# A change to a kernel

A Trainium2 kernel in raw Bass. Each change is traced through the code before it is run; then its result is given, and at the end why.

## The inputs

The reference program's inputs, by name, type and shape:

~~~text
L0_attn_x: float32 [8, 512, 128]
L0_attn_Wq: float32 [128, 128]
L0_attn_bq: float32 [128]
L0_attn_Wdown: float32 [128, 32]
L0_attn_bdown: float32 [32]
L0_attn_Wup: float32 [32, 256]
L0_attn_bup: float32 [256]
L0_attn_Wout: float32 [128, 128]
L0_attn_bout: float32 [128]
L0_ffn_ln1_weight: float32 [128]
L0_ffn_ln1_bias: float32 [128]
L0_ffn_ln2_weight: float32 [128]
L0_ffn_ln2_bias: float32 [128]
L0_ffn_qkv_weight: float32 [192, 128]
L0_ffn_proj_weight: float32 [128, 128]
L0_ffn_router_weight: float32 [128, 8]
L0_ffn_moe_w1: float32 [8, 128, 256]
L0_ffn_moe_w2: float32 [8, 256, 128]
~~~

## The kernel

This version passes the check below. Parts that the changes do not touch are left out, as marked.

~~~python
from contextlib import ExitStack
import numpy as np
import concourse.bass as bass
from concourse import mybir
F32 = mybir.dt.float32
BF16 = mybir.dt.bfloat16
U32 = mybir.dt.uint32
ALU = mybir.AluOpType
ACT = mybir.ActivationFunctionType
AX_X = mybir.AxisListType.X
P = 128
S, T, D = 8, 512, 128
TT = T // P
NT = S * TT
H, HD = 16, 8
LAT = 32
G, QH = 4, 4
GW = (QH + 2) * HD
QKV = G * GW
E, FF, TOPK = 8, 256, 2
FH = FF // P
CAP = int(np.ceil(S * T * TOPK / E * 1.25))
CT = CAP // P
SLOTS = E * CAP
HALVES = NT * E // P
EPS = 1e-5
SCALE = float(1.0 / np.sqrt(np.float32(HD)))
NEG = -3.0e38
TURNS = [(kind, int(h), g) for kind, h in ("z0", "z1", "z2", "x0", "z3", "b0", "x1", "b1", "x2", "x3", "b2", "b3") for g in range(2)]
PIECES = [("qkv", h, j) for h in range(TT) for j in reversed(range(S // 2))]
PIECE_BANK, VALUE_BANK, SUM_BANK = 2, 3, 4
PROJ_GROUPS = [(5, 0, 3), (6, 3, 6), (7, 6, 8)]
PQ = D + E
ZQ = QKV + E
PE_PV = [0, 1, 2, 6]
Q_BANK = (2, 3, 2, 5, 3, 5, 3, 5)
V_BANK = (4, 1, 4, 4, 6, 4, 6, 4)
PE_SCORES, SCORE_BANK = 1, (0, 7)
POOL_SCORES = {3: -1, 4: 0, 5: 1, 6: 3}
BANKS = 3
HEAD_BANK, LATE_HEAD_BANK, OUT_BANK = 6, 5, 7
ROW = D + 4
FIRST, SECOND = slice(0, D + 2), slice(2, ROW)
EXPONENTIAL_AFTER = {0: 3, 2: 4, 7: 6}
EXPONENTIAL_WITHIN = {5: 5}
COPY_AFTER = {0: 5, 2: 6}
OUT_AFTER = {0: 1, 2: 2, 3: 3, 6: 4}
POOL_GATES = S - 1
TAIL_BANK, FIRST_TAILS = (0, 1, 2, 3, 7, 0, 1, 2), 5
LAST_TURNED, LAST_OUT = (6, 3), (0, 1)
def build(nc, x, wq, bq, wdown, bdown, wupk, wupv, wout, bout, ln1w, ln1b, ln2w, ln2b,
          wqkv, wproj, wrouter, w1, w2, cos, sin, identf, ones1, tri, allones, rev8, ebase, dump, earlier, out):
    slots_d = nc.dram_tensor("slot_rows", (SLOTS + S * T * TOPK, ROW), F32, kind="Internal").ap()
    expert_d = nc.dram_tensor("expert_rows", (SLOTS + TOPK * CAP, D), F32, kind="Internal").ap()
    with ExitStack() as ctx:
        def sb(name, shape, dt=F32):
            return ctx.enter_context(nc.sbuf_tensor(name, shape, dt))
        def ps(name, shape, dt=F32):
            return ctx.enter_context(nc.psum_tensor(name, shape, dt))
        def sem(name):
            return ctx.enter_context(nc.semaphore(name))
        def room(of, at, *shape):
            n = int(np.prod(shape))
            names = [f"a{k}" for k in range(len(shape))]
            return of[:, at:at + n].rearrange(f"p ({' '.join(names)}) -> p {' '.join(names)}", **dict(zip(names, shape)))
# ... lines 66 to 74 left out
        C = {n: parts[n] if n in parts else sb("c_" + n, sizes[n], BF16 if n in ("tri", "allones", "earlier") else F32) for n in [*first, *later]}
# ... lines 76 to 81 left out
        rows_all = sb("rows_all", [P, TT * S * ROW])
        block_q = room(rows_all, 0, TT, G, S, QH * HD)
        block_kv = sb("block_kv", [P, TT, S, ZQ - D])
        q_copy = room(block_kv[:].rearrange("p a s c -> p (a s c)"), 0, S, 2 * D)
# ... lines 86 to 111 left out
        xeT = room(flat, 2 * CT * ROW, CAP)
        hT = room(flat, 2 * CT * ROW + CAP, FH, CAP)
        ye = room(flat, 2 * CT * ROW + 3 * CAP, 2, CT, D)
        w1_sb = room(flat, 2 * CT * ROW + 5 * CAP, 2, FF)
        w2_sb = room(flat, 2 * CT * ROW + 5 * CAP + 2 * FF, 2, FH, D)
        yg = room(flat, 0, S, TT, TOPK, D)
        aoT = sb("aoT", [P, T])
        def score_pair(s, p):
            return prodA if (s, p) <= (PE_SCORES, 0) else prodC
        def value_pair(s, p):
            return (prodB, prodA)[p] if s < S - 1 else (prodC, prodB)[p]
        def head_bank(s):
            return bank[HEAD_BANK if s < S // 2 else LATE_HEAD_BANK]
        UNIT = S * (S + 1) // 2 * QH * HD
        def from_key(kind, par, t):
            at = (t * S - t * (t - 1) // 2) * QH * HD
            return room(prod, (2 * kind + par) * 2 * UNIT, 2, UNIT)[:, :, at:at + (S - t) * QH * HD]
        grid = 2 * S * S * QH
        sc = score[:].rearrange("p l m -> p (l m)")[:, 0:grid].rearrange("p (l m t) -> p l m t", l=2, t=S)
        sc2 = [score[:].rearrange("p l m -> p (l m)")[:, (1 + i) * grid:(2 + i) * grid].rearrange("p (l m t) -> p l m t", l=2, t=S) for i in range(2)]
        ssum = [hsum[:, i, :].rearrange("p (l m) -> p l m", l=2) for i in range(2)]
        logit = sb("logit", [P, NT, E])
        best = sb("best", [P, TOPK, NT])
        onehot = room(flat, 2048, TOPK, NT, E)
        place = room(flat, 2560, NT, E)
        kept = room(flat, 2816, NT, E)
        placed = room(flat, 3072, TOPK, NT, E)
        tmp1 = sb("tmp1", [P, NT])
        slot = sb("slot", [P, TOPK, NT])
        other = sb("other", [P, TOPK, NT])
        gate = sb("gate", [P, TOPK, NT])
        ebase1 = sb("ebase1", [P, E])
        gate_e, to_e, none_e = sb("gate_e", [P, 2, CT]), sb("to_e", [P, 2, CT]), sb("none_e", [P, 2, CT])
        to_at = sb("to_at", [P, 2, CT], U32)
        tot16 = sb("tot16", [P, NT * E], BF16)
        mask16 = sb("mask16", [P, NT, E], BF16)
        scatter_at = sb("scatter_at", [P, TOPK, NT], U32)
        banks = ps("banks", [P, 8 * T])
        bank = [banks[:, i * T:(i + 1) * T] for i in range(8)]
        smax = bank[VALUE_BANK][:, S * G * HD:S * G * HD + 2 * S * QH].rearrange("p (l m) -> p l m", l=2)
        names = """first_in consts_in filled folds_made scaled_made wz_ready wz_kept lat_ready lat_kept wx_ready wx_kept
            router_made turned_w_kept router_ready router_kept wpx_kept
            moments spread_done dev_done off_done zb_done zb_part xn_done turned turn_kept piece_ready piece_kept ratio_done
            qk_prod qk_score s_max s_diff s_exp s_sum s_rsum v_placed pv_prod pv_ready unit_kept
            proj_ready h1_done proj_read spread2_done dev2_done off2_done z2_done row_of_logits
            route diff_done route_exp mask_done tot_ready tot_kept pos_ready index_done zero_done zero_out zero_rows scattered
            q_ready q_read k_ready k_kept v_ready v_read q_copied pool_made pool_read qk_summed own row_diff row_exp pv_made pv_summed ao_done ao_ready aoT_done attn_ready attn_done
            part_ready part_kept told gate_known to_known
            tail_in tail_sum silu_done gate_done res_done pool_gate pool_res""".split()
        W = {n: sem(n) for n in names}
        x_in = [sem(f"x_in{i}") for i in range(TT)]
        w_in, ye_out, y_out = ([sem(f"{n}{i}") for i in range(2)] for n in ("w_in", "ye_out", "y_out"))
        moe_in = [sem(f"moe_in{i}") for i in range(S)]
        xe_in = [sem(f"xe_in{i}") for i in range(2 * 3)]
        block = ctx.enter_context(nc.Block())
        def wait_past(eng, name, count):
            if count > 0:
                eng.wait_ge(W[name] if isinstance(name, str) else name, count)
        n_first, n_consts = 16 * len(first), 16 * len(later)
        chunks = [(i, min(T, CAP - i)) for i in range(0, CAP, T)]
        assert len(chunks) == 3
        PARTS = 3 + 3 * FH + 3
        def mrow(name, h, end=None):
            return mom[:, rows_of.index(name), h * S:(end or h + 1) * S]
        def turn_of(kind, h, g):
            k = TURNS.index((kind, h, g))
            return k + 1, bank[k % 2]
        def piece_of(kind, i, j):
            k = PIECES.index((kind, i, j))
            return k + 1, bank[piece_bank(k)]
        def piece_bank(k):
            return (PIECE_BANK, SUM_BANK)[k % 2] if k < S else PIECE_BANK
        def bank_free(k):
            return max([i + 1 for i in range(k) if piece_bank(i) == piece_bank(k)], default=0)
        def block_key(h, par, t):
            return block_kv[:, h, t, 2 * par * 2 * HD:2 * (par + 1) * 2 * HD].rearrange("p (l w) -> p l w", l=2)[:, :, 0:HD]
        def block_value(h, par, t):
            return block_kv[:, h, t, 2 * par * 2 * HD:2 * (par + 1) * 2 * HD].rearrange("p (l w) -> p l w", l=2)[:, :, HD:]
        def head_outside(s):
            return s in PE_PV
        def qk_product(eng, dst, s, a, q=None):
            at = slice(a * D, (a + 1) * D)
            if s == PE_SCORES:
                return eng.tensor_tensor(dst.rearrange("p (d h g) -> p d h g", h=H, g=H),
                                         bank[Q_BANK[s]][:, at].rearrange("p (h d) -> p d h", d=HD).unsqueeze(3).broadcast_to([P, HD, H, H]),
                                         k_all[:, s, at].rearrange("p (d g) -> p d g", d=HD).unsqueeze(2).broadcast_to([P, HD, H, H]), ALU.mult)
            return eng.tensor_tensor(dst.rearrange("p (h g d) -> p h g d", h=H, g=H),
                                     (bank[Q_BANK[s]][:, at] if q is None else q).rearrange("p (h d) -> p h d", d=HD).unsqueeze(2).broadcast_to([P, H, H, HD]),
                                     k_all[:, s, at].rearrange("p (g d) -> p g d", d=HD).unsqueeze(1).broadcast_to([P, H, H, HD]), ALU.mult)
        def pv_product(eng, s, a):
            p = score[:, s % 2, a * H * H:(a + 1) * H * H].rearrange("p (h g) -> p h g", g=H)
            v = bank[V_BANK[s]][:, a * D:(a + 1) * D]
            if head_outside(s):
                return eng.tensor_tensor(value_pair(s, a // 2)[:, a % 2, :].rearrange("p (h g d) -> p h g d", g=H, h=H),
                                         p.unsqueeze(3).broadcast_to([P, H, H, HD]),
                                         v.rearrange("p (g d) -> p g d", g=H).unsqueeze(1).broadcast_to([P, H, H, HD]), ALU.mult)
            return eng.tensor_tensor(value_pair(s, a // 2)[:, a % 2, :].rearrange("p (h d g) -> p h d g", g=H, h=H),
                                     p.unsqueeze(2).broadcast_to([P, H, HD, H]),
                                     v.rearrange("p (d g) -> p d g", g=H).unsqueeze(1).broadcast_to([P, H, HD, H]), ALU.mult)
        @block.sync
        def _(sp):
            def load_x(h):
                sp.dma_start(xn_all[:, h], x.rearrange("s (a p) d -> p a s d", p=P)[:, h]).then_inc(x_in[h], 16)
# ... lines 215 to 228 left out
            def load_weights(e):
                sp.dma_start(w1_sb[:, e % 2], w1[e]).then_inc(w_in[e % 2], 16)
                sp.dma_start(w2_sb[:, e % 2], w2[e].rearrange("(f p) d -> p f d", p=P)).then_inc(w_in[e % 2], 16)
            def load_rows(e):
                for q, (at, n) in enumerate(chunks):
                    sp.dma_start(xe[:, e % 2, at // P:(at + n) // P], slots_d[e * CAP + at:e * CAP + at + n, :]
                                 .rearrange("(a p) d -> p a d", p=P)).then_inc(xe_in[3 * (e % 2) + q], 16)
# ... lines 236 to 262 left out
        def _(dve):
            V = nc.vector
# ... lines 265 to 274 left out
            def link(name, ins):
                ins.then_inc(W[name], 1)
                count[name] += 1
                dve.wait_ge(W[name], count[name])
            def rows_seen(h):
                for s in range(S):
                    i = V.bn_stats(stat[:, h * S + s, :], xn_all[:, h, s, :])
                i.then_inc(W["moments"], 1)
                count["moments"] += 1
            def spreads(h, end, mean, dev, done):
                J = slice(h * S, end * S)
                dve.wait_ge(W["moments"], count["moments"])
                even, odd, mean, dev, dif, sq = stat[:, J, 1], stat[:, J, 4], *(mrow(n, h, end) for n in (mean, dev, "dif", "sq"))
                V.tensor_tensor(mean, even, odd, ALU.add)
                V.tensor_tensor(dif, even, odd, ALU.subtract)
                link("moments", V.tensor_tensor(sq, stat[:, J, 2], stat[:, J, 5], ALU.add))
                V.tensor_scalar(mean, mean, 0.5, None, ALU.mult)
                link("moments", V.tensor_tensor(dif, dif, dif, ALU.mult))
                V.scalar_tensor_tensor(dev, dif, float(D // 4), sq, ALU.mult, ALU.add).then_inc(W[done], 1)
            def scales(h, end, nth):
                dve.wait_ge(W["dev_done"], nth)
                at = rows_of.index("inv")
                J = slice(h * S, end * S)
                link("moments", V.reciprocal(mom[:, at:at + 2, J], mom[:, at - 2:at, J]))
                V.tensor_tensor(mrow("ratio", h, end), mrow("inv", h, end), mrow("dev_z", h, end), ALU.mult)
                V.scalar_tensor_tensor(mrow("off", h, end), mrow("mean", h, end), -1.0, mrow("inv", h, end), ALU.mult, ALU.mult)
                V.scalar_tensor_tensor(mrow("off_z", h, end), mrow("mean", h, end), -1.0, mrow("inv_z", h, end), ALU.mult, ALU.mult).then_inc(W["off_done"], 1)
            def twice_normed(h):
                for s in range(S // 2, S):
                    i = V.tensor_scalar(zb[:, h % 2, s, 1:], xn_all[:, h, s, 1:], mrow("mean", h)[:, s:s + 1], mrow("inv_z", h)[:, s:s + 1],
                                        ALU.subtract, ALU.mult)
                i.then_inc(W["zb_done"], 1)
            def normed(h):
                dve.wait_ge(W["zb_part"], h + 1)
                dve.wait_ge(W["zb_done"], h + 1)
                for s in range(S):
                    i = V.tensor_scalar(xn_all[:, h, s, :], xn_all[:, h, s, :], mrow("mean", h)[:, s:s + 1], mrow("inv", h)[:, s:s + 1],
                                        ALU.subtract, ALU.mult)
                i.then_inc(W["xn_done"], 1)
            def fold():
                dve.wait_ge(W["first_in"], n_first)
                V.tensor_scalar(keep[:], C["identf"][:, 0:1], -1.0, 1.0, ALU.mult, ALU.add)
                V.tensor_copy(only0[:, 0:1], C["ln1b"][:])
                V.tensor_scalar(less0, C["identf"][:], C["identf"][:, 0:1], None, ALU.subtract).then_inc(W["folds_made"], 1)
            dve.wait_ge(W["filled"], 2)
            dve.wait_ge(x_in[0], 16)
# ... lines 321 to 323 left out
            scales(0, 1, 1)
            twice_normed(0)
            for h in range(1, TT):
                dve.wait_ge(x_in[h], 16)
                rows_seen(h)
            spreads(1, TT, "mean", "spread", "spread_done")
            normed(0)
            scales(1, TT, 2)
            twice_normed(1)
            def scores_of_unit(u):
                par = u % 2
                wait_past(dve, "s_diff", u)
                wait_past(dve, "pv_prod", u - 1)
                for t in reversed(range(S)):
                    dve.wait_ge(W["qk_prod"], S * u + S - t)
                    i = V.tensor_reduce(sc[:, :, t * QH:, t], from_key(0, par, t).rearrange("p l (m d) -> p l m d", d=HD), AX_X, ALU.add)
                i.then_inc(W["qk_score"], 1)
                dve.wait_ge(W["qk_score"], u + 1)
                dve.wait_ge(W["v_placed"], max(1, (u + 1) // 2))
                V.tensor_reduce(smax, sc, AX_X, ALU.max).then_inc(W["s_max"], 1)
                dve.wait_ge(W["s_max"], u + 1)
                V.tensor_tensor(sc2[par], sc, smax.unsqueeze(3).broadcast_to([P, 2, S * QH, S]), ALU.subtract).then_inc(W["s_diff"], 1)
            def values_of_unit(u):
                h, par = u // 2, u % 2
                dve.wait_ge(W["s_exp"], u + 1)
                wait_past(dve, "unit_kept", u - 1)
                V.tensor_reduce(ssum[par], sc2[par], AX_X, ALU.add).then_inc(W["s_sum"], 1)
                wait_past(dve, "pv_ready", u - 1)
                dve.wait_ge(W["v_placed"], h + 1)
                v = bank[VALUE_BANK][:, 0:S * G * HD].rearrange("p (s g d) -> p s g d", s=S, g=G)
                for t in range(S):
                    i = V.tensor_tensor(from_key(1, par, t).rearrange("p l (m d) -> p l m d", d=HD),
                                        sc2[par][:, :, t * QH:, t].unsqueeze(3).broadcast_to([P, 2, (S - t) * QH, HD]),
                                        v[:, t, 2 * par:2 * par + 2].unsqueeze(2).broadcast_to([P, 2, (S - t) * QH, HD]), ALU.mult)
                i.then_inc(W["pv_prod"], 1)
                dve.wait_ge(W["s_sum"], u + 1)
                V.reciprocal(ssum[par], ssum[par]).then_inc(W["s_rsum"], 1)
            def keep_unit(u):
                h, par = u // 2, u % 2
                dve.wait_ge(W["pv_ready"], u + 1)
                dve.wait_ge(W["s_rsum"], u + 1)
                if u >= 4 and par == 0:
                    dve.wait_ge(W["turned"], turn_of("b", h - 2, 1)[0])
                for l in range(2):
                    at = (2 * par + l) * QH * HD
                    i = V.tensor_tensor(block_out[:, h % 2, :, at:at + QH * HD].rearrange("p s (q d) -> p s q d", d=HD),
                                        bank[SUM_BANK][:, l * S * QH * HD:(l + 1) * S * QH * HD].rearrange("p (s q d) -> p s q d", s=S, q=QH),
                                        ssum[par][:, l].rearrange("p (s q) -> p s q", s=S).unsqueeze(3).broadcast_to([P, S, QH, HD]), ALU.mult)
                i.then_inc(W["unit_kept"], 1)
            def step(ins):
                link("route", ins)
            by_token = lambda v, h, end: v.rearrange("p (s a) e -> p a s e", a=TT)[:, h:end]
            token_row = lambda v, h, end: v.rearrange("p (s a) -> p a s", a=TT)[:, h:end]
            def residual(h):
                dve.wait_ge(W["piece_kept"], piece_of("qkv", h, 0)[0])
                J = slice(h * S, (h + 1) * S)
                V.tensor_tensor(rlog[:, J], block_kv[:, h, :, QKV - D:], mrow("ratio", h).unsqueeze(2).broadcast_to([P, S, E]), ALU.mult).then_inc(W["row_of_logits"], 1)
                for j, (b, lo, hi) in enumerate(PROJ_GROUPS):
                    dve.wait_ge(W["proj_ready"], 3 * h + j + 1)
                    i = V.tensor_tensor(xn_all[:, h, lo:hi, :], bank[b][:, 0:(hi - lo) * PQ].rearrange("p (s c) -> p s c", c=PQ)[:, :, 0:D],
                                        xn_all[:, h, lo:hi, :], ALU.add)
                i.then_inc(W["h1_done"], 1)
                dve.wait_ge(W["row_of_logits"], h + 1)
                for b, lo, hi in PROJ_GROUPS:
                    i = V.tensor_tensor(rlog[:, h * S + lo:h * S + hi], bank[b][:, 0:(hi - lo) * PQ].rearrange("p (s c) -> p s c", c=PQ)[:, :, D:],
                                        rlog[:, h * S + lo:h * S + hi], ALU.add)
                i.then_inc(W["proj_read"], 1)
                dve.wait_ge(W["h1_done"], h + 1)
                rows_seen(h)
            wide = lambda v: v.unsqueeze(2).broadcast_to([P, v.shape[1], E])
            each = lambda v, n: v.unsqueeze(1).broadcast_to([P, n, E])
            def centred(h, end):
                J = slice(h * S, end * S)
                dve.wait_ge(W["router_kept"], 1)
                dve.wait_ge(W["proj_read"], end)
                step(V.tensor_tensor(rtmp[:, J], wide(mrow("mean2", h, end)), each(router[:, 0:E], (end - h) * S), ALU.mult))
                step(V.tensor_tensor(rtmp[:, J], rlog[:, J], rtmp[:, J], ALU.subtract))
            def choices(h, end, nth):
                J, n = slice(h * S, end * S), (end - h) * S
                dve.wait_ge(W["dev2_done"], nth)
                step(V.reciprocal(mrow("inv2", h, end), mrow("dev2", h, end)))
                V.scalar_tensor_tensor(mrow("off2", h, end), mrow("mean2", h, end), -1.0, mrow("inv2", h, end), ALU.mult, ALU.mult).then_inc(W["off2_done"], 1)
                step(V.tensor_tensor(rtmp[:, J], rtmp[:, J], wide(mrow("inv2", h, end)), ALU.mult))
                lg, t8, t1 = logit[:, J], rtmp[:, J], tmp1[:, J]
                step(V.tensor_tensor(lg, rtmp[:, J], each(router[:, E:], n), ALU.add))
                apart = lambda v: v.rearrange("p (a s) e -> p a s e", s=S)
                for k in range(TOPK):
                    hot = by_token(onehot[:, k], h, end)
                    top = mrow("dif" if k == 0 else "sq", h, end)
                    step(V.tensor_reduce(top, lg, AX_X, ALU.max))
                    step(V.tensor_tensor(t8, lg, wide(top), ALU.is_equal))
                    step(V.tensor_tensor(t8, t8, each(C["rev8"][:], n), ALU.mult))
                    step(V.tensor_reduce(t1, t8, AX_X, ALU.max))
                    if k == 0:
                        step(V.tensor_tensor(t8, t8, wide(t1), ALU.is_equal))
                        V.scalar_tensor_tensor(lg, t8, NEG, lg, ALU.mult, ALU.add)
                        step(V.tensor_copy(hot, apart(t8)))
                    else:
                        step(V.tensor_tensor(hot, apart(t8), apart(wide(t1)), ALU.is_equal))
                V.tensor_tensor(by_token(mask16[:], h, end), by_token(onehot[:, 0], h, end), by_token(onehot[:, 1], h, end), ALU.add).then_inc(W["mask_done"], 1)
            scores_of_unit(0)
            for u in range(2 * TT):
# ... lines 426 to 432 left out
            dve.wait_ge(W["consts_in"], n_consts)
            V.tensor_scalar(ebase1[:], C["ebase"][:], 1.0, None, ALU.add)
            residual(TT - 2)
            spreads(0, TT - 1, "mean2", "dev2", "spread2_done")
# ... lines 437 to 466 left out
            behind = placed[:, 0, 0:TOPK * NT // E].rearrange("p n e -> p (n e)").rearrange("p (k n) -> p k n", k=TOPK)
            V.scalar_tensor_tensor(scatter_at[:], slot[:], -1.0, behind, ALU.add, ALU.add).then_inc(W["index_done"], 1)
            def own(ins):
                link("own", ins)
# ... lines 471 to 505 left out
            def totals(s):
                dve.wait_ge(W["row_exp"], s + 1)
                own(V.tensor_reduce(hsum[:, s % 2], rows(score[:, s % 2]), AX_X, ALU.add))
                own(V.reciprocal(hsum[:, s % 2], hsum[:, s % 2]))
# ... lines 510 to 524 left out
            def normalize_last(p):
                at = slice(2 * p * D, 2 * (p + 1) * D)
                V.tensor_tensor(k_all[:, S - 1, at].rearrange("p (m d) -> p m d", d=HD), k_all[:, S - 1, at].rearrange("p (m d) -> p m d", d=HD),
                                hsum[:, (S - 1) % 2, 2 * p * H:2 * (p + 1) * H].unsqueeze(2).broadcast_to([P, 2 * H, HD]), ALU.mult).then_inc(W["ao_done"], 1)
            def normalize(s):
                if s in PE_PV:
                    dve.wait_ge(W["pv_summed"], 2 * PE_PV.index(s) + 2)
                    src = head_bank(s)
                else:
                    src = k_all[:, s]
                V.tensor_tensor(k_all[:, s].rearrange("p (m d) -> p m d", d=HD), src.rearrange("p (m d) -> p m d", d=HD),
                                hsum[:, s % 2].unsqueeze(2).broadcast_to([P, TT * H, HD]), ALU.mult).then_inc(W["ao_done"], 1)
            def gated_last(p):
                at = slice(2 * p * D, 2 * (p + 1) * D)
                dve.wait_ge(W["silu_done"], S)
                dve.wait_ge(W["attn_ready"], S + p)
                V.tensor_tensor(v_all[:, S - 1, at], v_all[:, S - 1, at], bank[LAST_OUT[p]][:, 0:2 * D], ALU.mult).then_inc(W["gate_done"], 1)
                dve.wait_ge(W["gate_done"], p + 1)
                dve.wait_ge(W["tail_in"], 16)
                V.tensor_tensor(xr[:, S - 1, 2 * p:2 * p + 2], xr[:, S - 1, 2 * p:2 * p + 2], v_all[:, S - 1, at].rearrange("p (a d) -> p a d", a=2), ALU.add).then_inc(W["res_done"], 1)
            dve.wait_ge(W["zero_out"], 16 * CT)
            dve.wait_ge(W["zero_rows"], 16 * S)
# ... lines 547 to 568 left out
        def _(pe):
            M = nc.tensor
            def turn(kind, h, g, src):
                k, dst = turn_of(kind, h, g)
                wait_past(pe, "turn_kept", k - 2)
                for a in range(TT):
                    i = M.transpose(dst[:, a * P:(a + 1) * P], src[:, g * TT + a, :], C["identf"][:])
                i.then_inc(W["turned"], 1)
            pe.wait_ge(W["first_in"], n_first)
# ... lines 578 to 583 left out
            def turn_twice_normed(h):
                pe.wait_ge(W["zb_part"], h + 1)
                pe.wait_ge(W["zb_done"], min(h + 1, 2))
                for g in range(2):
                    turn("z", h, g, zb[:, h % 2])
            def project_rows(h, pieces):
                for j in pieces:
                    k, dst = piece_of("qkv", h, j)
                    pe.wait_ge(W["turn_kept"], turn_of("z", h, j // 2)[0])
                    wait_past(pe, "piece_kept", bank_free(k - 1))
                    for i in range(2):
                        m = M.matmul(dst[:, i * ZQ:(i + 1) * ZQ], zT[:, h % 2, (2 * j + i) * P:(2 * j + i + 1) * P], wz[:], start=True, stop=True)
                    m.then_inc(W["piece_ready"], 1)
# ... lines 597 to 599 left out
            turn_twice_normed(1)
            project_rows(1, (3, 2, 1, 0))
            turn_twice_normed(2)
            project_rows(2, (3, 2))
            pe.wait_ge(W["consts_in"], n_consts)
            M.matmul(bank[5][0:LAT, 0:D], C["wdown"][:], less0, start=True, stop=True)
            M.transpose(bank[5][:, D:2 * D], C["wproj"][:], C["identf"][:]).then_inc(W["lat_ready"], 1)
            M.matmul(bank[6][:, 0:D], less0, C["wq"][:], start=True, stop=False)
            M.matmul(bank[6][:, 0:D], C["identf"][0:1, :], C["bq"][:], start=False, stop=True)
            pe.wait_ge(W["lat_kept"], 1)
            M.matmul(bank[6][:, D:2 * D], m33[:], C["wupk"][:], start=True, stop=True)
            M.matmul(bank[6][:, 2 * D:3 * D], m33[:], C["wupv"][:], start=True, stop=True).then_inc(W["wx_ready"], 1)
            pe.wait_ge(W["router_made"], 1)
            M.matmul(bank[7][:, 0:E], spread2, C["wrouter"][:], start=True, stop=True)
            M.matmul(bank[7][:, E:2 * E], spread2b, C["wrouter"][:], start=True, stop=True)
            pe.wait_ge(W["turned_w_kept"], 1)
            M.matmul(bank[7][:, 2 * E:3 * E], wprojT, router_s, start=True, stop=True).then_inc(W["router_ready"], 1)
            def turn_normed(h):
                pe.wait_ge(W["xn_done"], h + 1)
                for g in range(2):
                    turn("x", h, g, xn_all[:, h])
            def value_sums(u):
                par = u % 2
                pe.wait_ge(W["piece_kept"], S)
                pe.wait_ge(W["pv_prod"], u + 1)
                wait_past(pe, "unit_kept", u)
                total = bank[SUM_BANK].rearrange("p (l m d) -> p l m d", l=2, d=HD)
                for t in range(S):
                    i = M.matmul(total[:, :, t * QH:, :], C["identf"][:], from_key(1, par, t).rearrange("p l (m d) -> p l m d", d=HD),
                                 start=(t == 0), stop=(t == S - 1))
                i.then_inc(W["pv_ready"], 1)
            def turn_block(h):
                pe.wait_ge(W["unit_kept"], 2 * h + 2)
                for g in range(2):
                    turn("b", h, g, block_out[:, h % 2])
            def project_block(h):
                if h == 0:
                    pe.wait_ge(W["wpx_kept"], 1)
                    pe.wait_ge(W["wx_kept"], 1)
                wait_past(pe, "proj_read", h)
                wait_past(pe, "h1_done", h)
                for b, lo, hi in PROJ_GROUPS:
                    pe.wait_ge(W["turn_kept"], turn_of("b", h, 0 if hi <= TT else 1)[0])
                    for s in range(lo, hi):
                        i = M.matmul(bank[b][:, (s - lo) * PQ:(s - lo + 1) * PQ], bT[:, s * P:(s + 1) * P], wpx, start=True, stop=True)
                    i.then_inc(W["proj_ready"], 1)
            def project_heads(s, dst, block):
                pe.wait_ge(W["wx_kept"], 1)
                pe.wait_ge(W["turn_kept"], turn_of("x", TT - 1, s // TT)[0])
                for a in range(TT):
                    i = M.matmul(dst[:, a * D:(a + 1) * D], v_all[:, s, a * D:(a + 1) * D], wx[:, block, :], start=True, stop=True)
                return i
            def q_read(s):
                pe.wait_ge(W["q_read"], sum(1 if i in POOL_SCORES else 2 for i in range(s + 1)))
                wait_past(pe, "q_copied", sum(i in POOL_SCORES for i in range(s + 1)))
            def project_q(s):
                earlier = [i for i in range(s) if Q_BANK[i] == Q_BANK[s]]
                if earlier:
                    q_read(earlier[-1])
                elif Q_BANK[s] == PIECE_BANK:
                    pe.wait_ge(W["piece_kept"], len(PIECES))
                elif Q_BANK[s] == VALUE_BANK:
                    pe.wait_ge(W["s_diff"], 2 * TT)
                    pe.wait_ge(W["pv_prod"], 2 * TT)
                else:
                    pe.wait_ge(W["h1_done"], TT)
                    pe.wait_ge(W["proj_read"], TT)
                project_heads(s, bank[Q_BANK[s]], 0).then_inc(W["q_ready"], 1)
            def project_k(s):
                if s == 0:
                    pe.wait_ge(W["h1_done"], TT)
                    pe.wait_ge(W["proj_read"], TT)
                wait_past(pe, "k_kept", s)
                project_heads(s, bank[OUT_BANK], 1).then_inc(W["k_ready"], 1)
            def v_read(s):
                if s in PE_PV:
                    pe.wait_ge(W["pv_made"], 2 * PE_PV.index(s) + 2)
                else:
                    pe.wait_ge(W["v_read"], 2 * [i for i in range(S) if i not in PE_PV].index(s) + 2)
            def project_v(s):
                earlier = [i for i in range(s) if V_BANK[i] == V_BANK[s]]
                if earlier:
                    v_read(earlier[-1])
                elif V_BANK[s] == SUM_BANK:
                    pe.wait_ge(W["unit_kept"], 2 * TT)
                    pe.wait_ge(W["piece_kept"], len(PIECES))
                elif V_BANK[s] == HEAD_BANK:
                    pe.wait_ge(W["ao_done"], PE_PV[2] + 1)
                else:
                    pe.wait_ge(W["tot_kept"], 1)
                project_heads(s, bank[V_BANK[s]], 3 if head_outside(s) else 2).then_inc(W["v_ready"], 1)
            value_sums(0)
            project_rows(2, (1, 0))
            value_sums(1)
            turn_normed(0)
            turn_twice_normed(3)
            turn_block(0)
            value_sums(2)
            project_block(0)
            project_rows(3, (3, 2))
            value_sums(3)
            project_rows(3, (1, 0))
            turn_normed(1)
            turn_block(1)
            value_sums(4)
            project_block(1)
            turn_normed(2)
            value_sums(5)
            turn_normed(3)
            turn_block(2)
            value_sums(6)
            project_block(2)
            value_sums(7)
            turn_block(3)
            project_block(3)
            project_q(0)
            project_v(0)
            project_q(1)
            project_k(0)
            pe.wait_ge(W["mask_done"], 2)
            pe.wait_ge(W["turn_kept"], len(TURNS))
            mask = mask16[:].rearrange("p n e -> p (n e)")
            for h in range(HALVES):
                i = M.matmul(bank[1][:, h * P:(h + 1) * P], mask[:, h * P:(h + 1) * P], C["allones"][:], start=True, stop=True)
            i.then_inc(W["tot_ready"], 1)
            M.matmul(bank[0][:, 0:NT * E], C["tri"][:], mask, start=True, stop=False)
            pe.wait_ge(W["tot_kept"], 1)
            for h in range(HALVES):
                i = M.matmul(bank[0][:, 0:NT * E], tot16[:, h * P:(h + 1) * P], C["earlier"][:, h * NT * E:(h + 1) * NT * E],
                             start=False, stop=(h == HALVES - 1))
            i.then_inc(W["pos_ready"], 1)
            def expert(e):
                par = e % 2
                def free(k):
                    if PARTS * e + k >= BANKS:
                        pe.wait_ge(W["part_kept"], PARTS * e + k - BANKS + 1)
                    return bank[k % BANKS]
                for q in range(3):
                    dst = free(q)
                    pe.wait_ge(xe_in[3 * par + q], 16 * (e // 2 + 1))
                    for a in range(4 * q, min(4 * q + 4, CT)):
                        i = M.transpose(dst[:, (a % 4) * P:(a % 4 + 1) * P], xe[:, par, a, 2:2 + D], C["identf"][:])
                    i.then_inc(W["part_ready"], 1)
                pe.wait_ge(w_in[par], 32 * (e // 2 + 1))
                for f in range(FH):
                    for m, (at, n) in enumerate(chunks):
                        dst = free(3 + 3 * f + m)
                        pe.wait_ge(W["part_kept"], PARTS * e + m + 1)
                        M.matmul(dst[:, 0:n], w1_sb[:, par, f * P:(f + 1) * P], xeT[:, at:at + n],
                                 start=True, stop=True).then_inc(W["part_ready"], 1)
                for q in range(3):
                    dst = free(3 + 3 * FH + q)
                    pe.wait_ge(W["part_kept"], PARTS * e + 3 + 3 * (FH - 1) + q + 1)
                    for a in range(4 * q, min(4 * q + 4, CT)):
                        for f in range(FH):
                            i = M.matmul(dst[:, (a % 4) * P:(a % 4 + 1) * P], hT[:, f, a * P:(a + 1) * P],
                                         w2_sb[:, par, f, :], start=(f == 0), stop=(f == FH - 1))
                    i.then_inc(W["part_ready"], 1)
            def sum_scores(p):
                pe.wait_ge(W["q_read"], 2 * PE_SCORES + p + 1)
                for a in range(2):
                    for d in range(HD):
                        i = M.matmul(bank[SCORE_BANK[p]][:, a * H * H:(a + 1) * H * H], C["identf"][:],
                                     score_pair(PE_SCORES, p)[:, a, d * H * H:(d + 1) * H * H], start=(d == 0), stop=(d == HD - 1))
                i.then_inc(W["qk_summed"], 1)
            def sum_values(s, p):
                n = PE_PV.index(s)
                pe.wait_ge(W["pv_made"], 2 * n + p + 1)
                if s < S // 2:
                    wait_past(pe, "ao_done", PE_PV[n - 1] + 1 if n else 0)
                else:
                    q_read(S - 1)
                for g in range(H):
                    i = M.matmul(head_bank(s)[:, 2 * p * D:2 * (p + 1) * D].rearrange("p (a h d) -> p a h d", a=2, h=H), C["identf"][:],
                                 value_pair(s, p).rearrange("p a (h g d) -> p g a h d", g=H, h=H)[:, g], start=(g == 0), stop=(g == H - 1))
                i.then_inc(W["pv_summed"], 1)
# ... lines 776 to 786 left out
            def tail_start(s):
                wait_past(pe, "silu_done", s - FIRST_TAILS + 1)
                M.matmul(bank[TAIL_BANK[s]].rearrange("p (a d) -> p a d", a=TT), C["identf"][:], xn_all[:, :, s, :], start=True, stop=False)
            def tail_sum(s):
                pe.wait_ge(moe_in[s], 16)
                for k in range(TOPK):
                    for a in range(0, TT, 2):
                        i = M.matmul(bank[TAIL_BANK[s]][:, a * D:(a + 2) * D].rearrange("p (a d) -> p a d", a=2), C["identf"][:], yg[:, s, a:a + 2, k, :], start=False, stop=(k == TOPK - 1 and a == TT - 2))
                i.then_inc(W["tail_sum"], 1)
            def last_bias(p):
                M.matmul(bank[LAST_OUT[p]][:, 0:2 * D].rearrange("p (a d) -> p a d", a=2), C["ones1"][:], C["bout"][:].unsqueeze(1).broadcast_to([1, 2, D]), start=True, stop=False)
            def attention_out_last(p):
                pe.wait_ge(W["ao_done"], S + p)
                for a in range(2):
                    i = M.transpose(bank[LAST_TURNED[p]][:, a * P:(a + 1) * P], k_all[:, S - 1, (2 * p + a) * D:(2 * p + a + 1) * D], C["identf"][:])
                i.then_inc(W["ao_ready"], 1)
                pe.wait_ge(W["aoT_done"], S + p)
                for a in range(2):
                    i = M.matmul(bank[LAST_OUT[p]][:, a * D:(a + 1) * D], aoT[:, (2 * p + a) * P:(2 * p + a + 1) * P], C["wout"][:], start=False, stop=(a == 1))
                i.then_inc(W["attn_ready"], 1)
# ... lines 807 to 864 left out
        def _(act):
            A = nc.scalar
            def twice_normed(h):
                act.wait_ge(W["off_done"], min(h, 1) + 1)
                if h >= 2:
                    act.wait_ge(W["turned"], turn_of("z", h - 2, 1)[0])
                for s in range(S // 2 if h < 2 else S):
                    i = A.activation(zb[:, h % 2, s, 1:], xn_all[:, h, s, 1:], ACT.Identity, bias=mrow("off_z", h)[:, s:s + 1], scale=mrow("inv_z", h)[:, s:s + 1])
                i.then_inc(W["zb_part"], 1)
            def normed(h):
                act.wait_ge(W["zb_part"], h + 1)
                wait_past(act, "zb_done", min(h + 1, 2))
                for s in range(S):
                    i = A.activation(xn_all[:, h, s, :], xn_all[:, h, s, :], ACT.Identity, bias=mrow("off", h)[:, s:s + 1], scale=mrow("inv", h)[:, s:s + 1])
                i.then_inc(W["xn_done"], 1)
            def keep_turned(kind, h, g, dst):
                k, src = turn_of(kind, h, g)
                act.wait_ge(W["turned"], k)
                A.copy(dst[:, g * T:(g + 1) * T], src[:]).then_inc(W["turn_kept"], 1)
            def keep_z(h):
                if h >= 2:
                    act.wait_ge(W["piece_ready"], piece_of("qkv", h - 2, 0)[0])
                for g in range(2):
                    keep_turned("z", h, g, zT[:, h % 2])
            def keep_qkv(h, pieces):
                for j in pieces:
                    k, src = piece_of("qkv", h, j)
                    act.wait_ge(W["piece_ready"], k)
                    two = src[:, 0:2 * ZQ].rearrange("p (a c) -> p a c", a=2)
                    A.copy(block_q[:, h, :, 2 * j:2 * j + 2, :].rearrange("p g a c -> p a g c"), two[:, :, 0:D].rearrange("p a (g c) -> p a g c", g=G))
                    A.copy(block_kv[:, h, 2 * j:2 * j + 2, :], two[:, :, D:]).then_inc(W["piece_kept"], 1)
            def keep_normed(h):
                for g in range(2):
                    k, src = turn_of("x", h, g)
                    act.wait_ge(W["turned"], k)
                    A.activation(v_all[:, g * TT:(g + 1) * TT, h * D:(h + 1) * D], src[:].rearrange("p (s d) -> p s d", s=TT), ACT.Identity,
                                 bias=C["identf"][:, 0:1], scale=keep[:]).then_inc(W["turn_kept"], 1)
            def keep_block(h):
                wait_past(act, "proj_ready", 3 * h)
                for g in range(2):
                    keep_turned("b", h, g, bT)
            def keep_k(s):
                act.wait_ge(W["k_ready"], s + 1)
                if s == PE_SCORES:
                    i = A.copy(k_all[:, s, :].rearrange("p (a d g) -> p a g d", a=TT, d=HD), bank[OUT_BANK].rearrange("p (a g d) -> p a g d", a=TT, d=HD))
                else:
                    i = A.copy(k_all[:, s, :], bank[OUT_BANK])
                i.then_inc(W["k_kept"], 1)
            def copy_q(s):
                act.wait_ge(W["q_ready"], s + 1)
                A.copy(q_copy[:, s], bank[Q_BANK[s]][:, 2 * D:]).then_inc(W["q_copied"], 1)
            def place_values(h):
                act.wait_ge(W["piece_kept"], piece_of("qkv", h, 0)[0])
                wait_past(act, "pv_prod", 2 * h)
                A.copy(bank[VALUE_BANK][:, 0:S * G * HD].rearrange("p (s g d) -> p s g d", s=S, g=G),
                       block_kv[:, h, :, 0:QKV - D].rearrange("p s (g w) -> p s g w", g=G)[:, :, :, HD:]).then_inc(W["v_placed"], 1)
            def exponentials_of_unit(u):
                act.wait_ge(W["s_diff"], u + 1)
                A.activation(sc2[u % 2], sc2[u % 2], ACT.Exp, scale=SCALE).then_inc(W["s_exp"], 1)
            def second_roots(h, end, nth):
                act.wait_ge(W["spread2_done"], nth)
                A.activation(mrow("dev2", h, end), mrow("dev2", h, end), ACT.Sqrt, bias=eps[:, 0:1], scale=1.0 / D).then_inc(W["dev2_done"], 1)
            def rows_of_slots(h):
                act.wait_ge(W["off2_done"], 1 if h < TT - 1 else 2)
                act.wait_ge(W["qk_prod"], 2 * TT * S)
                for s in range(S):
                    i = A.activation(z2x[:, h, s, 2:2 + D], xn_all[:, h, s, :], ACT.Identity, bias=mrow("off2", h)[:, s:s + 1], scale=mrow("inv2", h)[:, s:s + 1])
                i.then_inc(W["z2_done"], 1)
            def first_roots(h, end, nth):
                act.wait_ge(W["spread_done"], nth)
                A.activation(mrow("dev_z", h, end), mrow("spread", h, end), ACT.Sqrt, bias=eps[:, 1:2], scale=(1.0 + EPS) / D)
                A.activation(mrow("dev", h, end), mrow("spread", h, end), ACT.Sqrt, bias=eps[:, 0:1], scale=1.0 / D).then_inc(W["dev_done"], 1)
# ... lines 937 to 964 left out
            A.activation(spread2, C["identf"][:], ACT.Identity, bias=C["ln2w"][:], scale=0.0)
            A.activation(spread2b, C["identf"][:], ACT.Identity, bias=C["ln2b"][:], scale=0.0).then_inc(W["router_made"], 1)
            A.copy(wprojT, bank[5][:, D:2 * D]).then_inc(W["turned_w_kept"], 1)
            A.copy(wpx[:, 0:D], C["wproj"][:])
# ... lines 969 to 973 left out
            A.copy(router[:], bank[7][:, 0:2 * E]).then_inc(W["router_kept"], 1)
            A.copy(wpx[:, D:], bank[7][:, 2 * E:3 * E]).then_inc(W["wpx_kept"], 1)
            exponentials_of_unit(2)
            keep_qkv(2, (1, 0))
# ... lines 978 to 1009 left out
            def exponentials(s):
                act.wait_ge(W["row_diff"], s + 1)
                A.activation(score[:, s % 2, :], score[:, s % 2, :], ACT.Exp, scale=SCALE).then_inc(W["row_exp"], 1)
            def expert(e):
                par = e % 2
                wait_past(act, "part_ready", PARTS * e)
                for m, (at, n) in enumerate(chunks):
                    act.wait_ge(W["part_ready"], PARTS * e + m + 1)
                    A.activation(xeT[:, at:at + n], bank[m % BANKS][:, 0:n], ACT.Identity, bias=C["ln2b"][:], scale=C["ln2w"][:]).then_inc(W["part_kept"], 1)
                for f in range(FH):
                    for m, (at, n) in enumerate(chunks):
                        k = 3 + 3 * f + m
                        act.wait_ge(W["part_ready"], PARTS * e + k + 1)
                        A.activation(hT[:, f, at:at + n], bank[k % BANKS][:, 0:n], ACT.Gelu_apprx_tanh).then_inc(W["part_kept"], 1)
                if e in EXPONENTIAL_WITHIN:
                    exponentials(EXPONENTIAL_WITHIN[e])
# ... lines 1026 to 1033 left out
            def keep_attention(s):
                act.wait_ge(W["ao_ready"], s + 1)
                wait_past(act, "attn_ready", s)
                A.copy(aoT[:], bank[OUT_BANK]).then_inc(W["aoT_done"], 1)
                act.wait_ge(W["attn_ready"], s + 1)
                A.copy(k_all[:, s, :], bank[OUT_BANK]).then_inc(W["attn_done"], 1)
            def keep_attention_last(p):
                act.wait_ge(W["ao_ready"], S + p)
                act.wait_ge(W["attn_ready"], S - 1)
                A.copy(aoT[:, 2 * p * P:2 * (p + 1) * P], bank[LAST_TURNED[p]][:, 0:2 * P]).then_inc(W["aoT_done"], 1)
            def gates(s):
                act.wait_ge(W["tail_sum"], s + 1)
                act.wait_ge(W["v_ready"], s + 1)
                A.activation(v_all[:, s, :], bank[TAIL_BANK[s]], ACT.Silu).then_inc(W["silu_done"], 1)
# ... lines 1048 to 1075 left out
        def _(pool):
            Q = nc.gpsimd
            def key_products(u):
                h, par = u // 2, u % 2
                wait_past(pool, "qk_score", u - 1)
                q = block_q[:, h, 2 * par:2 * par + 2].rearrange("p l s (q d) -> p l (s q) d", d=HD)
                for t in reversed(range(S)):
                    pool.wait_ge(W["piece_kept"], piece_of("qkv", h, t // 2)[0])
                    Q.tensor_tensor(from_key(0, par, t).rearrange("p l (m d) -> p l m d", d=HD), q[:, :, t * QH:],
                                    block_key(h, par, t).unsqueeze(2).broadcast_to([P, 2, (S - t) * QH, HD]), ALU.mult).then_inc(W["qk_prod"], 1)
            for u in range(2 * TT):
                key_products(u)
# ... lines 1088 to 1096 left out
            def score_products(s):
                n = list(POOL_SCORES).index(s)
                pool.wait_ge(W["k_kept"], s + 1)
                pool.wait_ge(W["q_copied"], n + 1)
                wait_past(pool, "pool_read", n)
                for i in range(2):
                    m = qk_product(Q, pool_prod[:, i], s, 2 + i, q_copy[:, s, i * D:(i + 1) * D])
                m.then_inc(W["pool_made"], 1)
            def read_slots(e):
# ... lines 1106 to 1109 left out
                wait_past(pool, ye_out[par], 16 * CT * (e // 2))
                Q.tensor_tensor(gate_e[:, par], xe[:, par, :, 0], xe[:, par, :, ROW - 2], ALU.add).then_inc(W["gate_known"], 1)
                Q.tensor_tensor(to_e[:, par], xe[:, par, :, 1], xe[:, par, :, ROW - 1], ALU.add).then_inc(W["told"], 1)
                pool.wait_ge(W["told"], e + 1)
                Q.tensor_scalar(none_e[:, par], to_e[:, par], 0.0, None, ALU.is_equal).then_inc(W["to_known"], 1)
                pool.wait_ge(W["to_known"], 4 * e + 1)
                Q.tensor_tensor(none_e[:, par], none_e[:, par], C["dump"][:, par * NT:par * NT + CT], ALU.mult).then_inc(W["to_known"], 1)
                pool.wait_ge(W["to_known"], 4 * e + 2)
                Q.tensor_tensor(to_e[:, par], to_e[:, par], none_e[:, par], ALU.add).then_inc(W["to_known"], 1)
                pool.wait_ge(W["to_known"], 4 * e + 3)
                Q.tensor_copy(to_at[:, par], to_e[:, par]).then_inc(W["to_known"], 1)
# ... lines 1121 to 1136 left out
            for s in range(POOL_GATES):
# ... lines 1138 to 1140 left out
                pool.wait_ge(W["pool_gate"], s + 1)
                Q.tensor_tensor(xr[:, s], xr[:, s], v_all[:, s, :].rearrange("p (a d) -> p a d", a=TT), ALU.add).then_inc(W["pool_res"], 1)
def kernel(L0_attn_x, L0_attn_Wq, L0_attn_bq, L0_attn_Wdown, L0_attn_bdown, L0_attn_Wup, L0_attn_bup, L0_attn_Wout,
           L0_attn_bout, L0_ffn_ln1_weight, L0_ffn_ln1_bias, L0_ffn_ln2_weight, L0_ffn_ln2_bias, L0_ffn_qkv_weight,
# ... lines 1145 to 1156 left out
    arrays = dict(
# ... lines 1158 to 1164 left out
        identf=np.eye(P, dtype=np.float32), ones1=np.ones((1, P), np.float32),
        earlier=own(np.kron(np.triu(np.ones((NT, NT), np.float32), 1), np.eye(E, dtype=np.float32))
                    .reshape(HALVES, P, NT * E).transpose(1, 0, 2)).reshape(P, -1).astype(bf16),
        tri=np.triu(np.ones((P, P), np.float32), 1).astype(bf16), allones=np.ones((P, P), bf16),
        rev8=np.tile(np.arange(E, 0, -1, dtype=np.float32), (P, 1)),
        ebase=np.tile(np.arange(E, dtype=np.float32) * CAP, (P, 1)),
# ... lines 1171 to 1173 left out
    aps = {n: nc.dram_tensor(f"in_{n}", a.shape, mybir.dt.from_np(a.dtype), kind="ExternalInput").ap() for n, a in arrays.items()}
    out = nc.dram_tensor("out", (S, T, D), F32, kind="ExternalOutput").ap()
# ... lines 1176 to 1179 left out
~~~

## The check

Each version is built for the chip and then run in the instruction-level simulator with its race detector on. The run must end, and the outputs must be finite and agree with the reference within bounds. A version can fail by a data race, a semaphore race, a deadlock, NaN or inf, wrong values, a read of memory that it has not written, or a refusal by the build. The simulator fills memory that was never written with NaN and refuses most reads of bytes that still belong to an earlier tile. The race detector takes semaphore waits and drains, with what follows from them, as order. Queue order serves between TensorE's matmuls and transposes, except in the row-tile case below; on another engine it does not order a compute instruction's write after an earlier compute instruction's read, whatever the distance. It also counts as data races, when nothing orders them, two engines on one PSUM bank and 32-partition quadrant, reads included; two matmuls from different row tiles of one tiling mode into one bank and quadrant; and two Pool instructions in which different Q7 cores both read or both write the same 16 partitions, the cores being counted from each operand's start partition. A wait on an engine's compute instruction covers its earlier compute instructions. Most reads of SBUF or PSUM bytes last written under another tensor's name are refused, padding included.

## Change 1, to the kernel above

~~~diff
--- before.py
+++ after.py
@@ -130,6 +130,9 @@
         sc = score[:].rearrange("p l m -> p (l m)")[:, 0:grid].rearrange("p (l m t) -> p l m t", l=2, t=S)
         sc2 = [score[:].rearrange("p l m -> p (l m)")[:, (1 + i) * grid:(2 + i) * grid].rearrange("p (l m t) -> p l m t", l=2, t=S) for i in range(2)]
         ssum = [hsum[:, i, :].rearrange("p (l m) -> p l m", l=2) for i in range(2)]
+        def exp_total(par):
+            at = 3 * T // 4 + par * 2 * S * QH
+            return bank[PROJ_GROUPS[-1][0]][:, at:at + 2 * S * QH].rearrange("p (l m) -> p l m", l=2)
         logit = sb("logit", [P, NT, E])
         best = sb("best", [P, TOPK, NT])
         onehot = room(flat, 2048, TOPK, NT, E)
@@ -152,7 +155,7 @@
         names = """first_in consts_in filled folds_made scaled_made wz_ready wz_kept lat_ready lat_kept wx_ready wx_kept
             router_made turned_w_kept router_ready router_kept wpx_kept
             moments spread_done dev_done off_done zb_done zb_part xn_done turned turn_kept piece_ready piece_kept ratio_done
-            qk_prod qk_score s_max s_diff s_exp s_sum s_rsum v_placed pv_prod pv_ready unit_kept
+            qk_prod qk_score s_max s_diff s_exp exp_summed s_rsum v_placed pv_prod pv_ready unit_kept
             proj_ready h1_done proj_read spread2_done dev2_done off2_done z2_done row_of_logits
             route diff_done route_exp mask_done tot_ready tot_kept pos_ready index_done zero_done zero_out zero_rows scattered
             q_ready q_read k_ready k_kept v_ready v_read q_copied pool_made pool_read qk_summed own row_diff row_exp pv_made pv_summed ao_done ao_ready aoT_done attn_ready attn_done
@@ -342,12 +345,11 @@
                 dve.wait_ge(W["v_placed"], max(1, (u + 1) // 2))
                 V.tensor_reduce(smax, sc, AX_X, ALU.max).then_inc(W["s_max"], 1)
                 dve.wait_ge(W["s_max"], u + 1)
+                wait_past(dve, "exp_summed", u - 1)
                 V.tensor_tensor(sc2[par], sc, smax.unsqueeze(3).broadcast_to([P, 2, S * QH, S]), ALU.subtract).then_inc(W["s_diff"], 1)
             def values_of_unit(u):
                 h, par = u // 2, u % 2
                 dve.wait_ge(W["s_exp"], u + 1)
-                wait_past(dve, "unit_kept", u - 1)
-                V.tensor_reduce(ssum[par], sc2[par], AX_X, ALU.add).then_inc(W["s_sum"], 1)
                 wait_past(dve, "pv_ready", u - 1)
                 dve.wait_ge(W["v_placed"], h + 1)
                 v = bank[VALUE_BANK][:, 0:S * G * HD].rearrange("p (s g d) -> p s g d", s=S, g=G)
@@ -356,8 +358,9 @@
                                         sc2[par][:, :, t * QH:, t].unsqueeze(3).broadcast_to([P, 2, (S - t) * QH, HD]),
                                         v[:, t, 2 * par:2 * par + 2].unsqueeze(2).broadcast_to([P, 2, (S - t) * QH, HD]), ALU.mult)
                 i.then_inc(W["pv_prod"], 1)
-                dve.wait_ge(W["s_sum"], u + 1)
-                V.reciprocal(ssum[par], ssum[par]).then_inc(W["s_rsum"], 1)
+                dve.wait_ge(W["exp_summed"], u + 1)
+                wait_past(dve, "unit_kept", u - 1)
+                V.reciprocal(ssum[par], exp_total(par)).then_inc(W["s_rsum"], 1)
             def keep_unit(u):
                 h, par = u // 2, u % 2
                 dve.wait_ge(W["pv_ready"], u + 1)
@@ -375,6 +378,7 @@
             by_token = lambda v, h, end: v.rearrange("p (s a) e -> p a s e", a=TT)[:, h:end]
             token_row = lambda v, h, end: v.rearrange("p (s a) -> p a s", a=TT)[:, h:end]
             def residual(h):
+                dve.wait_ge(W["exp_summed"], min(2 * h + 4, 2 * TT))
                 dve.wait_ge(W["piece_kept"], piece_of("qkv", h, 0)[0])
                 J = slice(h * S, (h + 1) * S)
                 V.tensor_tensor(rlog[:, J], block_kv[:, h, :, QKV - D:], mrow("ratio", h).unsqueeze(2).broadcast_to([P, S, E]), ALU.mult).then_inc(W["row_of_logits"], 1)
@@ -618,6 +622,15 @@
                 pe.wait_ge(W["xn_done"], h + 1)
                 for g in range(2):
                     turn("x", h, g, xn_all[:, h])
+            def exp_sums(u):
+                par = u % 2
+                pe.wait_ge(W["wpx_kept"], 1)
+                wait_past(pe, "proj_read", u // 2 - 1)
+                wait_past(pe, "s_rsum", u)
+                pe.wait_ge(W["s_exp"], u + 1)
+                for t in range(S):
+                    i = M.matmul(exp_total(par), C["identf"][:], sc2[par][:, :, :, t], start=(t == 0), stop=(t == S - 1))
+                i.then_inc(W["exp_summed"], 1)
             def value_sums(u):
                 par = u % 2
                 pe.wait_ge(W["piece_kept"], S)
@@ -637,6 +650,7 @@
                     pe.wait_ge(W["wpx_kept"], 1)
                     pe.wait_ge(W["wx_kept"], 1)
                 wait_past(pe, "proj_read", h)
+                pe.wait_ge(W["s_rsum"], min(2 * h + 3, 2 * TT))
                 wait_past(pe, "h1_done", h)
                 for b, lo, hi in PROJ_GROUPS:
                     pe.wait_ge(W["turn_kept"], turn_of("b", h, 0 if hi <= TT else 1)[0])
@@ -688,27 +702,35 @@
                 else:
                     pe.wait_ge(W["tot_kept"], 1)
                 project_heads(s, bank[V_BANK[s]], 3 if head_outside(s) else 2).then_inc(W["v_ready"], 1)
+            exp_sums(0)
             value_sums(0)
             project_rows(2, (1, 0))
+            exp_sums(1)
             value_sums(1)
             turn_normed(0)
             turn_twice_normed(3)
+            exp_sums(2)
             turn_block(0)
             value_sums(2)
             project_block(0)
             project_rows(3, (3, 2))
+            exp_sums(3)
             value_sums(3)
             project_rows(3, (1, 0))
             turn_normed(1)
+            exp_sums(4)
             turn_block(1)
             value_sums(4)
             project_block(1)
             turn_normed(2)
+            exp_sums(5)
             value_sums(5)
             turn_normed(3)
+            exp_sums(6)
             turn_block(2)
             value_sums(6)
             project_block(2)
+            exp_sums(7)
             value_sums(7)
             turn_block(3)
             project_block(3)
~~~

### Trace

1. The hunks in order.
 - `exp_total(par)`: 64 columns of bank 7 at 384 + 64·par.
 - Names: `s_sum` gives way to `exp_summed`.
 - `scores_of_unit`: new wait `exp_summed` >= u-1 before the write of `sc2[par]`.
 - `values_of_unit`: the DVE sum into `ssum[par]` goes, with its `s_sum` wait; the `unit_kept` wait moves; the reciprocal reads `exp_total(par)` after `exp_summed` >= u+1.
 - `residual(h)`: new wait `exp_summed` >= min(2h+4, 8).
 - PE `exp_sums(u)`: eight identity matmuls into bank 7, with waits `wpx_kept`, `proj_read`, `s_rsum`, `s_exp`.
 - `project_block(h)`: new wait `s_rsum` >= min(2h+3, 8).
 - PE schedule: eight `exp_sums` calls.

2. Columns and shapes. S=8, QH=4, so 2·S·QH = 64. T=512, so parity 0 takes columns 384..447 and parity 1 takes 448..511, the bank's last. The bank's projection group `(7, 6, 8)` takes 2·PQ = 272 columns. The ranges are disjoint. `sc2[par][:, :, :, t]` is [128, 2, 32] at an element step of 8, and the output is [128, 2, 32]. K and M are 128 and N is 64, fp32, so PE reads SBUF and writes PSUM legally. The reciprocal has one PSUM input and an SBUF output, legal on VectorE.

3. Does another `start=True` in bank 7 damage an open sum? The Trainium skill's PSUM page says `first_mm` clears written-bits over the whole bank on its quadrants, not the data. Each `exp_sums` issues t=0..7 without another matmul between, so its own group stays intact. Each `project_block` matmul is start and stop alone. A finished total beside a new projection keeps its data. No accumulation is lost.

4. Is the sum the same value? The removed line summed `sc2[par]` over its last axis t; the matmuls add the same eight slices through the identity. Every element was read by the old reduction as well, masked ones included, so no new bytes are read. Finite entries times zero add nothing from other partitions. The values match to rounding.

5. Who else holds bank 7 early? PE writes the router products and ACT copies them under `router_kept` and then `wpx_kept`. `exp_sums` waits for `wpx_kept`, the later of the two ACT copies, which covers both. Before the first reciprocal, `exp_summed` >= 1 carries that order on to DVE.

6. PE against the reciprocal. `exp_sums(u)` waits `s_rsum` >= u, so reciprocal(u-1) is complete; reciprocal(u) waits `exp_summed` >= u+1. For u=1 the values are 1 and 2; for u=7 they are 7 and 8. Strict alternation keeps the two off the bank together, whichever parity is used.

7. PE projections against the reciprocal. Before `project_block(0)` PE has issued sums 0..2, and the wait is `s_rsum` >= 3. Before block 1 it has issued 0..4 and the wait is 5; block 2: 0..6 and 7; block 3: 0..7 and 8. Each issued total has been read before the projection writes bank 7.

8. DVE `residual` reads of bank 7 against PE. After `project_block(0)` comes `exp_sums(3)`; residual(0) waits `exp_summed` >= 4, so it has finished. The next bank-7 writer, `exp_sums(4)`, waits `proj_read` >= 4//2-1 = 1, which covers all residual(0) reads. For h=1: `exp_summed` >= 6 and `exp_sums(6)` waits `proj_read` >= 2. For h=2: `exp_summed` >= 8 follows `exp_sums(7)`, and `project_block(3)` waits `proj_read` >= 3. `project_k(0)` later waits `proj_read` = 4. The bank is closed.

9. `sc2` reuse. scores(u) writes `sc2[par]`, last read by `exp_sums(u-2)`, whose count is u-1: the new wait's exact value. The older DVE reads are covered by `pv_prod` >= u-1. The matmuls read after `s_exp` >= u+1. `ssum[par]` is overwritten only after `unit_kept` >= u-1, which means keep_unit(u-2) is done; its first writer is now the reciprocal, and keep_unit waits `s_rsum`.

10. Can the new waits form a cycle at the start? `exp_sums(0)` waits for ACT's `wpx_kept`. `router_ready` precedes it on PE. ACT may run exponentials of units 0 and 1 first, and these need scores(1). Does scores(1) come before values(0), which now waits for `exp_summed` >= 1? The loop is left out in part. Yet scores(2) writes `smax` in bank 3 requiring only `v_placed` >= 1, while `place_values(1)` writes that bank after `pv_prod` >= 2. In a passing kernel that suggests scores(2) before values(1) on DVE. The scores therefore likely run one unit ahead, and ACT's printed `exponentials_of_unit(2)` comes after `wpx_kept`. scores(2) waits only for `exp_summed` >= 1. No cycle there.

11. The middle. residual(0) must follow values(2), since `project_block(0)` follows `value_sums(2)` on PE. It now also needs scores(3), which runs before values(2). So `exp_sums(3)` can be met: `s_rsum` >= 3 and `s_exp` >= 4. Its place directly before `value_sums(3)` asks nothing of ACT that `value_sums(3)` did not already ask through `pv_prod`.

12. Does residual(0) precede values(4) on DVE? reciprocal(4) needs `exp_sums(4)`, which needs `proj_read` >= 1. If residual(0) came after values(4), the two would wait for ever. Its call is among the lines left out after `for u in range(2 * TT):`. The printed residual(TT-2), h=2, follows the loop, hence unit 7 = 2h+3; the same spacing puts residual(0) after unit 3 and residual(1) after unit 5. The new count 2h+4 fits that. The printed lines show no cycle, but do not prove the place.

13. `exp_sums(4)` and `exp_sums(6)` stand before `turn_block(1)` and `turn_block(2)`, so PE waits there for `s_exp` 5 and 7. ACT's order of those exponentials against `keep_block` is left out. For unit 2 the printed exponential comes ahead of the rest, and scores run a unit ahead, so nothing printed contradicts it.

14. At the end, `exp_sums(7)` needs `s_rsum` >= 7 and `proj_read` >= 2; values(7) then waits for 8. residual(2) waits for 8 after the loop, and `project_block(3)` needs `s_rsum` 8. All counts are reachable: eight increments each of `s_rsum` and `exp_summed`. No printed line still names `s_sum`.

15. Weighing: bank 7 is the riskiest new access, a PE write beside DVE reads; the waits of steps 5 to 8, among them the `s_rsum` waits in `exp_sums` and `project_block` and the `exp_summed` wait in `residual`, close it. The remaining danger is a deadlock through unprinted DVE or ACT order. The forecast is a pass, with deadlock the next most likely.

Verdict before the run: it passes the check (chance of passing: 77 in 100).

### Result

The version passed the check. It also gave the right result on a Trainium2 chip.

## Why change 1 passed

A near version failed with a data race:

~~~text
PsumBankConflict: PSUM bank conflict (core 0): DVE READ(banks) and the earlier PE WRITE(banks) both use PSUM bank 7, partitions 0-31, and nothing orders them: the earlier instruction is PE instruction #140 and engine DVE is only synchronized with PE instructions through #132.
Prior Instruction I-1318 :  PE Matmult out=[dt.float32@banks_set+3720:[[4096, 128], [1, 136]]] in=[dt.float32@flat_set+10064:[[10240, 128], [1, 136]], dt.float32@flat_set+4992:[[10240, 128], [1, 128]]] start_tensor_calc=True stop_tensor_calc=True tile_size=(128, 128) tile_position=(0, 0)  update:S[proj_ready]++1
[cut]
~~~

From that version to this one (the hunks that bear on the fault; 2 others are left out):

~~~diff
--- before.py
+++ after.py
@@ -359,8 +359,10 @@
                                         v[:, t, 2 * par:2 * par + 2].unsqueeze(2).broadcast_to([P, 2, (S - t) * QH, HD]), ALU.mult)
                 i.then_inc(W["pv_prod"], 1)
+                dve.wait_ge(W["exp_summed"], u + 1)
+                wait_past(dve, "unit_kept", u - 1)
+                V.reciprocal(ssum[par], exp_total(par)).then_inc(W["s_rsum"], 1)
             def keep_unit(u):
                 h, par = u // 2, u % 2
                 dve.wait_ge(W["pv_ready"], u + 1)
-                V.reciprocal(ssum[par], exp_total(par)).then_inc(W["s_rsum"], 1)
                 dve.wait_ge(W["s_rsum"], u + 1)
                 if u >= 4 and par == 0:
@@ -626,9 +637,4 @@
                 pe.wait_ge(W["pv_prod"], u + 1)
                 wait_past(pe, "unit_kept", u)
-                if u == 0:
-                    pe.wait_ge(W["wpx_kept"], 1)
-                for t in range(S):
-                    i = M.matmul(exp_total(par), C["identf"][:], sc2[par][:, :, :, t], start=(t == 0), stop=(t == S - 1))
-                i.then_inc(W["exp_summed"], 1)
                 total = bank[SUM_BANK].rearrange("p (l m d) -> p l m d", l=2, d=HD)
                 for t in range(S):
@@ -645,4 +651,5 @@
                     pe.wait_ge(W["wx_kept"], 1)
                 wait_past(pe, "proj_read", h)
+                pe.wait_ge(W["s_rsum"], min(2 * h + 3, 2 * TT))
                 wait_past(pe, "h1_done", h)
                 for b, lo, hi in PROJ_GROUPS:
~~~

The weakest place is bank 7, which holds the exponential totals at columns 384 to 511 and the projection group `(7, 6, 8)` at columns 0 to 271. Separate columns give no safety: the message and the Trainium skill's PSUM page both count a bank and quadrant, not an address.

The near version took the reciprocal in `keep_unit`, behind `pv_ready` only, and its `project_block` lacked the `s_rsum` wait. PE could therefore go from `value_sums(u)` straight into projections while DVE read `exp_total(par)`.

The message shows this. The prior instruction updates `proj_ready` and writes at 3720 = 7·512 + 136, the second matmul of the bank-7 group. DVE was ordered only through PE #132, eight before #140; a block has eight matmuls, so #132 is likely the `pv_ready` matmul just before the block. The DVE read is likely `V.reciprocal(ssum[par], exp_total(par))`, perhaps of unit 2.

Here `pe.wait_ge(W["s_rsum"], min(2 * h + 3, 2 * TT))` asks for 3, 5, 7 and 8, exactly the sums PE has issued before each block. In the other direction, `exp_sums` waits for `proj_read` and `s_rsum`, and `residual` waits for `exp_summed`.

The trace in hindsight. The forecast was right. Step 7 decided it, with steps 6 and 8 for the other orders on bank 7; the counts 3, 5, 7, 8 for `s_rsum`, 4, 6, 8 for `exp_summed` and 1, 2, 3 for `proj_read` recompute. Steps 10 to 13 rested partly on left-out DVE and ACT order: the one-unit lead of the scores, the place of residual(0) and residual(1), and the exponentials against `keep_block`. The pass settles that none of these deadlocks.

To carry over. When a new total shares a PSUM bank with other TensorE output, check that PE waits for the other engine's read of the total before its next write anywhere in that bank and quadrant, and that reads of the older output are kept apart from the new matmuls, even where columns are disjoint.
